# A change to a kernel

A Trainium2 kernel in Tile for eight cores. Each change is traced through the code before it is run; then its result is given, and at the end why.

## The reference

~~~python
import numpy as np
import jax
import jax.numpy as jnp
def _softmax(x, axis=-1):
    return jax.nn.softmax(x, axis=axis)
def _gelu(x):
    return jax.nn.gelu(x, approximate=True)
def _silu(x):
    return jax.nn.silu(x)
def _sigmoid(x):
    return jax.nn.sigmoid(x)
def _layernorm(x, axis=-1, eps=1e-05):
    m = jnp.mean(x, axis=axis, keepdims=True)
    v = jnp.var(x, axis=axis, keepdims=True)
    return (x - m) / jnp.sqrt(v + eps)
def _scatter_add(tgt, idx, src, axis=0):
    return tgt.at[idx].add(src)
def _segment_sum(src, seg, n):
    return jax.ops.segment_sum(src, seg, n)
kernel_name = 'mk_adaln_d1_jaxref_r4_7e2388'
def setup_float32(seed: int=0):
    np.random.seed(seed)
    _w = jnp.asarray
    def _L0_attn_setup():
        import jax, jax.numpy as jnp
        import numpy as np
        EMBED_DIM = 256
        NUM_HEADS = 16
        DEPTH = 12
        HEAD_DIM = EMBED_DIM // NUM_HEADS // 2
        LAMBDA_INIT = float(0.8 - 0.6 * np.exp(-0.3 * DEPTH))
        B, T = (2, 512)
        key = jax.random.key(0)
        ks = jax.random.split(key, 10)
        s = 0.02
        return {'query': jax.random.normal(ks[0], (B, T, EMBED_DIM), jnp.float32), 'Wq': jax.random.normal(ks[1], (EMBED_DIM, EMBED_DIM), jnp.float32) * s, 'Wk': jax.random.normal(ks[2], (EMBED_DIM, EMBED_DIM), jnp.float32) * s, 'Wv': jax.random.normal(ks[3], (EMBED_DIM, EMBED_DIM), jnp.float32) * s, 'Wo': jax.random.normal(ks[4], (EMBED_DIM, EMBED_DIM), jnp.float32) * s, 'lambda_q1': jax.random.normal(ks[5], (HEAD_DIM,), jnp.float32) * 0.1, 'lambda_k1': jax.random.normal(ks[6], (HEAD_DIM,), jnp.float32) * 0.1, 'lambda_q2': jax.random.normal(ks[7], (HEAD_DIM,), jnp.float32) * 0.1, 'lambda_k2': jax.random.normal(ks[8], (HEAD_DIM,), jnp.float32) * 0.1, 'subln_w': jnp.ones((2 * HEAD_DIM,), jnp.float32)}
    _L0_attn_in = _L0_attn_setup()
    def _L0_ffn_setup():
        import jax, jax.numpy as jnp
        import numpy as np
        EPS = 1e-05
        @jax.custom_vjp
        def ste_quantize(w):
            scale = jnp.maximum(jnp.mean(jnp.abs(w)), EPS)
            return jnp.clip(jnp.round(w / scale), -1.0, 1.0)
        def _ste_fwd(w):
            return (ste_quantize(w), None)
        def _ste_bwd(_, g):
            return (g,)
        ste_quantize.defvjp(_ste_fwd, _ste_bwd)
        key = jax.random.key(0)
        k1, k2 = jax.random.split(key)
        x = jax.random.normal(k1, (8, 2048, 256), dtype=jnp.float32)
        weight = jax.random.normal(k2, (256, 256), dtype=jnp.float32) * 0.02
        return {'x': x, 'weight': weight}
    _L0_ffn_in = _L0_ffn_setup()
    _L0_c = _w((lambda *s: np.random.randn(*s).astype(np.float32) * 0.05)(4, 256))
    _L0_wmod = _w((lambda *s: np.random.randn(*s).astype(np.float32) * 0.05)(256, 6 * 256) * 256 ** (-0.5))
    _d = {'L0_attn_query': _L0_attn_in['query'], 'L0_attn_Wq': _L0_attn_in['Wq'], 'L0_attn_Wk': _L0_attn_in['Wk'], 'L0_attn_Wv': _L0_attn_in['Wv'], 'L0_attn_Wo': _L0_attn_in['Wo'], 'L0_attn_lambda_q1': _L0_attn_in['lambda_q1'], 'L0_attn_lambda_k1': _L0_attn_in['lambda_k1'], 'L0_attn_lambda_q2': _L0_attn_in['lambda_q2'], 'L0_attn_lambda_k2': _L0_attn_in['lambda_k2'], 'L0_attn_subln_w': _L0_attn_in['subln_w'], 'L0_ffn_weight': _L0_ffn_in['weight'], 'L0_c': _L0_c, 'L0_wmod': _L0_wmod}
    _x0 = _d['L0_attn_query']
    _d['L0_attn_query'] = jax.random.normal(jax.random.fold_in(jax.random.key(0), 1), (4, 2048, 256), dtype=_x0.dtype)
    del _x0
    return _d
def reference_float32(L0_attn_query, L0_attn_Wq, L0_attn_Wk, L0_attn_Wv, L0_attn_Wo, L0_attn_lambda_q1, L0_attn_lambda_k1, L0_attn_lambda_q2, L0_attn_lambda_k2, L0_attn_subln_w, L0_ffn_weight, L0_c, L0_wmod):
    def _L0_attn_ref(query, Wq, Wk, Wv, Wo, lambda_q1, lambda_k1, lambda_q2, lambda_k2, subln_w):
        import jax, jax.numpy as jnp
        import numpy as np
        EMBED_DIM = 256
        NUM_HEADS = 16
        DEPTH = 12
        HEAD_DIM = EMBED_DIM // NUM_HEADS // 2
        LAMBDA_INIT = float(0.8 - 0.6 * np.exp(-0.3 * DEPTH))
        B, T = (2, 512)
        Bsz, Tt, E = query.shape
        H, hd = (NUM_HEADS, HEAD_DIM)
        scaling = hd ** (-0.5)
        q = jnp.einsum('bte,fe->btf', query, Wq).reshape(Bsz, Tt, 2 * H, hd).transpose(0, 2, 1, 3)
        k = jnp.einsum('bse,fe->bsf', query, Wk).reshape(Bsz, Tt, 2 * H, hd).transpose(0, 2, 1, 3)
        v = jnp.einsum('bse,fe->bsf', query, Wv).reshape(Bsz, Tt, H, 2 * hd).transpose(0, 2, 1, 3)
        q = q * scaling
        scores = jnp.einsum('bhtd,bhsd->bhts', q, k)
        attn_w = jax.nn.softmax(scores.astype(jnp.float32), axis=-1).astype(q.dtype)
        lam1 = jnp.exp(jnp.sum(lambda_q1 * lambda_k1))
        lam2 = jnp.exp(jnp.sum(lambda_q2 * lambda_k2))
        lam = lam1 - lam2 + LAMBDA_INIT
        aw = attn_w.reshape(Bsz, H, 2, Tt, Tt)
        aw = aw[:, :, 0] - lam * aw[:, :, 1]
        attn = jnp.einsum('bhts,bhsd->bhtd', aw, v)
        x32 = attn.astype(jnp.float32)
        normed = (x32 * jax.lax.rsqrt(jnp.mean(x32 * x32, axis=-1, keepdims=True) + 1e-05)).astype(attn.dtype)
        attn = normed * subln_w
        attn = attn * (1.0 - LAMBDA_INIT)
        out = attn.transpose(0, 2, 1, 3).reshape(Bsz, Tt, H * 2 * hd)
        return jnp.einsum('bte,fe->btf', out, Wo)
    def _L0_ffn_ref(x, weight):
        import jax, jax.numpy as jnp
        import numpy as np
        EPS = 1e-05
        @jax.custom_vjp
        def ste_quantize(w):
            scale = jnp.maximum(jnp.mean(jnp.abs(w)), EPS)
            return jnp.clip(jnp.round(w / scale), -1.0, 1.0)
        def _ste_fwd(w):
            return (ste_quantize(w), None)
        def _ste_bwd(_, g):
            return (g,)
        ste_quantize.defvjp(_ste_fwd, _ste_bwd)
        w_ternary = ste_quantize(weight)
        scale = jnp.maximum(jnp.mean(jnp.abs(weight)), EPS)
        return jnp.einsum('bsi,oi->bso', x, w_ternary * scale)
    x = L0_attn_query
    mod = (_silu(L0_c) @ L0_wmod).reshape(L0_c.shape[0], 6, 1, -1)
    sa, ca, ga, sb, cb, gb = (mod[:, 0], mod[:, 1], mod[:, 2], mod[:, 3], mod[:, 4], mod[:, 5])
    ga = (2 * (ga >= 0) - 1) * jnp.maximum(jnp.abs(ga), 0.25)
    gb = (2 * (gb >= 0) - 1) * jnp.maximum(jnp.abs(gb), 0.25)
    h = _layernorm(x, axis=-1) * (1 + ca) + sa
    x = x + ga * _L0_attn_ref(h, L0_attn_Wq, L0_attn_Wk, L0_attn_Wv, L0_attn_Wo, L0_attn_lambda_q1, L0_attn_lambda_k1, L0_attn_lambda_q2, L0_attn_lambda_k2, L0_attn_subln_w)
    h = _layernorm(x, axis=-1) * (1 + cb) + sb
    x = x + gb * _L0_ffn_ref(h, L0_ffn_weight)
    return x
_drawn_inputs = setup_float32
def setup_float32(seed=0):
    import zlib
    import numpy as np
    out = dict(_drawn_inputs(seed))
    spreads = {'L0_attn_subln_w': (1.0, 0.6)}
    factors = {'L0_attn_Wq': 4.673,
     'L0_attn_Wk': 4.588,
     'L0_attn_Wv': 4.17,
     'L0_attn_Wo': 4.221,
     'L0_attn_lambda_q1': 8.0,
     'L0_attn_lambda_k1': 8.0,
     'L0_attn_lambda_q2': 8.0,
     'L0_attn_lambda_k2': 8.0}
    for name, (base, spread) in spreads.items():
        noise = np.random.default_rng([zlib.crc32(name.encode()), seed]).standard_normal(out[name].shape)
        drawn = base * np.exp(spread * noise) if base else spread * noise
        out[name] = jnp.asarray(drawn.astype(out[name].dtype))
    for name, factor in factors.items():
        out[name] = (out[name] * factor).astype(out[name].dtype)
    return out
def setup_inputs():
    return {k: jnp.asarray(v).astype(jnp.bfloat16) for k, v in setup_float32(0).items()}
def reference(**inputs):
    out = reference_float32(**{k: v.astype(jnp.float32) for k, v in inputs.items()})
    return jax.tree.map(lambda v: v.astype(jnp.bfloat16), out)
~~~

## The kernel

This version passes the check below. Parts that the changes do not touch are left out, as marked.

~~~python
import contextlib
from collections import deque
import numpy as np
import concourse.bass as bass
from concourse import mybir
from concourse.libnrt import PhysicalAddress, get_dma_mask_from_physical, logical_to_physical_core_id
from concourse.masks import make_identity
F32 = mybir.dt.float32
BF16 = mybir.dt.bfloat16
I16 = mybir.dt.int16
I32 = mybir.dt.int32
AF = mybir.ActivationFunctionType
ALU = mybir.AluOpType
AX = mybir.AxisListType
LAMBDA_INIT = float(0.8 - 0.6 * np.exp(-0.3 * 12))
EPS = 1e-5
QSCALE = float(8 ** -0.5 * 128.0 * np.log2(np.e))
EXP_SCALE = float(np.log(2.0) / 128.0)
C0 = 2.015625
THETA = float(np.log2(0.33180817732757184))
T_BIAS = float(127 * 128 + 128.0 * THETA)
SUM_LO, SUM_HI = float(2.0 ** -60), float(2.0 ** 100)
def input_shard_spec():
    return {
        "L0_attn_query": (("core_a", "core_b"), None, None),
        "L0_c": (("core_a", "core_b"), None),
    }
def kernel(tc, ins, outs):
# ... lines 29 to 33 left out
    with (
        tc.tile_pool(name="const", bufs=1) as cp,
        tc.tile_pool(name="work", bufs=2) as wp,
        tc.tile_pool(name="epool", bufs=8) as ep,
        tc.tile_pool(name="dpool", bufs=4) as dp,
        contextlib.ExitStack() as stack,
    ):
        PSUM = bass.MemoryType.PSUM
        nc.scalar.preload_act_table_set("natural_log_exp_and_others")
        x_t = [cp.tile([128, 8, 256], BF16, name=f"x{hx}") for hx in range(2)]
        wmod = cp.tile([128, 2, 1536], BF16, name="wmod")
        wmod_v = ins["L0_wmod"][:, :].rearrange("(o p) f -> p o f", p=128)
        cT = cp.tile([128, 2], BF16, name="cT")
        lamv = cp.tile([128, 4, 8], BF16, name="lamv")
        subrow = cp.tile([128, 16], BF16, name="subrow")
        def load_x(hx, j):
            src_off = half * 1024 if hx == 0 else (1 - half) * 1024
            xv = xq[0, bass.ds(src_off, 1024), :].rearrange("(p t) e -> p t e", p=128)
            nc.sync.dma_start(out=x_t[hx][:, 4 * j:4 * j + 4, :], in_=xv[:, 4 * j:4 * j + 4, :])
        def load_w(name, eng):
            t = cp.tile([128, 2, 256], BF16, name="n_" + name)
            eng.dma_start(out=t[:], in_=ins[name][:, :].rearrange("(o p) e -> p o e", p=128))
            return t
# ... lines 57 to 71 left out
        wo_n = load_w("L0_attn_Wo", nc.sync)
        wf_n = load_w("L0_ffn_weight", nc.sync)
        ident = cp.tile([128, 128], BF16, name="ident")
        epsb = cp.tile([128, 1], F32, name="epsb")
        nc.gpsimd.memset(epsb[:], EPS)
        make_identity(nc, ident[:])
        mask4 = cp.tile([128, 4], F32, name="mask4")
        v_t = [cp.tile([128, 4, 16, 32], BF16, name=f"v{sc}") for sc in range(4)]
        v0_t = [cp.tile([128, 4, 16, 32], BF16, name=f"w{sc}") for sc in range(4)]
        ones = cp.tile([128, 128], F32, name="ones")
        def v_pads(sc):
            for vt, one in ((v_t[sc], 1.0), (v0_t[sc], C0)):
                nc.gpsimd.memset(vt[:].bitcast(F32)[:, :, :, 8:16], 0.0)
                nc.gpsimd.memset(vt[:, :, :, 16:17], one)
        mod = cp.tile([128, 12], F32, name="mod")
        opc = cp.tile([128, 4], F32, name="opc")
        silu = cp.tile([128, 2], BF16, name="silu")
        kT = [cp.tile([128, 2, 512], BF16, name=f"kT{sc}") for sc in range(4)]
        qm = [cp.tile([128, 2, 4, 512], BF16, name=f"qm{t}") for t in range(2)]
        xTs = [cp.tile([128, 2, 512], BF16, name=f"xT{sc}") for sc in range(4)]
# ... lines 92 to 94 left out
        def bank(name, tag="d", dt=F32):
            return ps["a"].tile([128, 512 if dt == F32 else 1024], dt, name=name, tag=tag)
        def rstd_of(dst, src, scale):
            nc.scalar.activation(dst, src, AF.Ln, bias=epsb[:, 0:1], scale=scale)
            nc.scalar.activation(dst, dst, AF.Exp, scale=-0.5)
        def mod_part(j0, j1, pmod):
            for j in range(j0, j1):
                for o in range(2):
                    nc.tensor.matmul(pmod[:, j:j + 1], lhsT=wmod[:, o, 128 * j:128 * j + 128],
                                     rhs=silu[:, o:o + 1], start=(o == 0), stop=(o == 1))
            nc.vector.tensor_copy(mod[:, j0:j1], pmod[:, j0:j1])
        def transpose_w(src, pt):
            for o in range(2):
                for e in range(2):
                    nc.tensor.transpose(pt[:, 256 * e + 128 * o:256 * e + 128 * o + 128],
                                        src[:, o, 128 * e:128 * e + 128], ident[:])
        def bn(sc, ts):
            if sc not in lnb:
                lnb[sc] = wp.tile([128, 4, 2], F32, name="mv")
            sts = [wp.tile([128, 6], F32, name="st", bufs=4) for t in ts]
            for t, st in zip(ts, sts):
                nc.vector.bn_stats(out=st[:], in_=x_t[sc // 2][:, (sc % 2) * 4 + t, :])
            for t, st in zip(ts, sts):
                nc.vector.bn_aggr(out=lnb[sc][:, t, :], in_=st[:])
        def ln_rstd(sc):
            mv = lnb[sc]
            rs = wp.tile([128, 4], F32, name="rs")
            rstd_of(rs[:], mv[:, :, 1], 1.0)
            lnb[sc] = (mv, rs)
        def ln_nmr(sc):
            mv, rs = lnb.pop(sc)
            nmr = wp.tile([128, 4], F32, name="nmr")
            nc.vector.scalar_tensor_tensor(out=nmr[:], in0=mv[:, :, 0], scalar=-1.0, in1=rs[:],
                                           op0=ALU.mult, op1=ALU.mult)
            return rs, nmr
        def ln_norm(sc, engs):
            rs, nmr = ln_nmr(sc)
            xh = wp.tile([128, 4, 256], BF16, name="xh")
            for t in range(4):
                engs[t].tensor_scalar(out=xh[:, t, :], in0=x_t[sc // 2][:, (sc % 2) * 4 + t, :],
                                      scalar1=rs[:, t:t + 1], scalar2=nmr[:, t:t + 1],
                                      op0=ALU.mult, op1=ALU.add)
            lnb[sc] = xh
        def x_tr(sc, px0, px1):
            xh = lnb.pop(sc)
            for e, px in ((0, px0), (1, px1)):
                for t in range(4):
                    nc.tensor.transpose(px[:, 128 * t:128 * t + 128], xh[:, t, 128 * e:128 * e + 128], ident[:])
        def x_affine(dst, px, e, k, on_act):
            if on_act:
                nc.scalar.activation(dst, px, AF.Identity, bias=mod[:, 3 * k + e:3 * k + e + 1],
                                     scale=opc[:, k + e:k + e + 1])
            else:
                nc.vector.tensor_scalar(out=dst, in0=px, scalar1=opc[:, k + e:k + e + 1],
                                        scalar2=mod[:, 3 * k + e:3 * k + e + 1], op0=ALU.mult, op1=ALU.add)
        def proj(dst, w, sc, f):
            for e in range(2):
                nc.tensor.matmul(dst, lhsT=w[:, 256 * e + 128 * f:256 * e + 128 * f + 128], rhs=xTs[sc][:, e, :],
                                 start=(e == 0), stop=(e == 1))
        def v_mm(pv, sc, tp):
            for t in range(2):
                for e in range(2):
                    nc.tensor.matmul(pv[:, 256 * t:256 * t + 256],
                                     lhsT=xTs[sc][:, e, 128 * (2 * tp + t):128 * (2 * tp + t) + 128],
                                     rhs=wvT[:, 256 * e:256 * e + 256], start=(e == 0), stop=(e == 1))
            return v_t[sc][:, 2 * tp:2 * tp + 2, :, 0:16], pv[:].rearrange("p (t h d) -> p t h d", t=2, d=16)
        def v0_of(sc):
            nc.gpsimd.tensor_scalar(out=v0_t[sc][:, :, :, 0:16], in0=v_t[sc][:, :, :, 0:16],
                                    scalar1=C0, scalar2=0.0, op0=ALU.mult, op1=ALU.add)
        def mask_q(eng, tch, c, i):
            eng.tensor_scalar(out=qm[tch][:, c, i, :], in0=qts[(tch, c)][:], scalar1=mask4[:, i:i + 1],
                              scalar2=0.0, op0=ALU.mult, op1=ALU.add)
        cf = cp.tile([128, 2], F32, name="cf")
        sg = cp.tile([128, 2], F32, name="sg")
        wkT = cp.tile([128, 512], BF16, name="wkT")
        wqT = cp.tile([128, 512], BF16, name="wqT")
        wvT = cp.tile([128, 512], BF16, name="wvT")
        pool_ops, vec_ops = nc.gpsimd, nc.vector
        ET = mybir.EngineType
        def manual():
            m = tc.manual_schedule(engines={ET.PE, ET.Activation, ET.DVE, ET.Pool})
            m.__enter__()
            return m
        order = [manual()]
        with tc.tile_pool(name="ps_p", bufs=1, space=PSUM) as pp:
            def pbank(name, dt=BF16):
                return pp.tile([128, 1024 if dt == BF16 else 512], dt, name=name)
            ptk, ptq, ptv = pbank("ptk"), pbank("ptq"), pbank("ptv")
            pmod = pbank("pmod0", F32)
            px0, px1 = pbank("px0"), pbank("px1")
            pk, pq = pbank("pk0", F32), pbank("pq0", F32)
            junk = cp.tile([128, 256], F32, name="junk")
            nc.vector.memset(junk[:], 0.0)
            def warm(n):
                for _ in range(n):
                    nc.tensor.matmul(pq[:], lhsT=junk[:, 0:64].bitcast(BF16), rhs=junk[:].bitcast(BF16),
                                     start=True, stop=True)
            warm(9)
            nc.vector.tensor_copy(cf[:], cT[:])
            nc.scalar.activation(sg[:], cf[:], AF.Exp, scale=-1.0)
            nc.vector.tensor_scalar(out=sg[:], in0=sg[:], scalar1=1.0, scalar2=3.0e38, op0=ALU.add, op1=ALU.min)
            nc.vector.reciprocal(out=sg[:], in_=sg[:])
            nc.vector.tensor_mul(silu[:], sg[:], cf[:])
            nc.vector.tensor_reduce(
                out=mask4[:], in_=ident[:].rearrange("p (r i d) -> p i r d", r=4, i=4),
                op=ALU.add, axis=AX.XY)
            nc.vector.tensor_scalar_mul(mask4[:], mask4[:], QSCALE)
            transpose_w(wk_n, ptk)
            nc.scalar.copy(wkT[:], ptk[:, 0:512])
            mod_part(0, 4, pmod)
            warm(6)
            bn(0, range(4))
            transpose_w(wq_n, ptq)
            ln_rstd(0)
            warm(4)
            ln_norm(0, (vec_ops, vec_ops, pool_ops, vec_ops))
            nc.vector.tensor_scalar_add(opc[:, 0:2], mod[:, 2:4], 1.0)
            nc.scalar.copy(wqT[:], ptq[:, 0:512])
            x_tr(0, px0, px1)
            x_affine(xTs[0][:, 0, :], px0[:, 0:512], 0, 0, False)
            x_affine(xTs[0][:, 1, :], px1[:, 0:512], 1, 0, True)
            proj(pk[:], wkT, 0, 0)
            proj(pq[:], wqT, 0, 0)
            nc.scalar.copy(kT[0][:, 0, :], pk[:])
            nc.vector.tensor_scalar_mul(qm[0][:, 0, 0, :], pq[:], mask4[:, 0:1])
            transpose_w(wv_n, ptv)
            nc.scalar.copy(wvT[:], ptv[:, 0:512])
            qts[(0, 0)] = wp.tile([128, 512], BF16, name="qt", bufs=4)
            nc.vector.tensor_copy(qts[(0, 0)][:], pq[:])
            v_pads(0)
            bn(1, range(4))
            every = cp.tile([128, 8, 1024], BF16, name="every")
        ps["a"] = stack.enter_context(tc.tile_pool(name="ps_a", bufs=1, space=PSUM, reuse_waits="tile"))
        ps_s = tc.tile_pool(name="ps_s", bufs=2, space=PSUM, reuse_waits="tile")
        ps["s"] = ps_s.__enter__()
        def prep_items(sc):
            def tr():
                px = bank("px", "d", BF16)
                x_tr(sc, px[:, 0:512], px[:, 512:1024])
                for e in range(2):
                    x_affine(xTs[sc][:, e, :], px[:, 512 * e:512 * e + 512], e, 0, False)
            def k0():
                pk = bank("pk")
                proj(pk[:], wkT, sc, 0)
                nc.vector.tensor_copy(kT[sc][:, 0, :], pk[:])
            return [tr, k0] + v_items(sc)
        def v_items(sc):
            def vv(tp):
                pv = bank("pv")
                nc.vector.tensor_copy(*v_mm(pv, sc, tp))
                if tp == 1:
                    v0_of(sc)
            return [lambda: vv(0), lambda: vv(1)]
        def k1(sc):
            pk = bank("pk")
            proj(pk[:], wkT, sc, 1)
            nc.vector.tensor_copy(kT[sc][:, 1, :], pk[:])
        def q_item(tch, c):
            pq = bank("pq")
            proj(pq[:], wqT, tch, c)
            qts[(tch, c)] = wp.tile([128, 512], BF16, name="qt", bufs=4)
            nc.vector.tensor_copy(qts[(tch, c)][:], pq[:])
        gate = cp.tile([128, 4], F32, name="gate")
        g_abs = cp.tile([128, 4], F32, name="g_abs")
        nlam = cp.tile([128, 1], F32, name="nlam")
        woT = cp.tile([128, 2, 256], BF16, name="woT")
        wfT = cp.tile([128, 2, 256], BF16, name="wfT")
        wo_s = cp.tile([128, 2, 256], BF16, name="wo_s")
        subs = cp.tile([128, 1], F32, name="subs")
        wabs = cp.tile([128, 2, 256], F32, name="wabs")
        wsum = cp.tile([128, 1], F32, name="wsum")
        wsc = cp.tile([128, 1], F32, name="wsc")
        hsc = cp.tile([128, 2], F32, name="hsc")
        gsc = cp.tile([128, 2], F32, name="gsc")
        tpos = cp.tile([128, 2, 256], BF16, name="tpos")
        tneg = cp.tile([128, 2, 256], BF16, name="tneg")
        def w_lam():
            lp = cp.tile([128, 2, 8], F32, name="lp")
            ls = cp.tile([128, 2], F32, name="ls")
            nc.vector.tensor_mul(lp[:, 0, :], lamv[:, 0, :], lamv[:, 1, :])
            nc.vector.tensor_mul(lp[:, 1, :], lamv[:, 2, :], lamv[:, 3, :])
            nc.vector.tensor_reduce(out=ls[:], in_=lp[:], op=ALU.add, axis=AX.X)
            nc.scalar.activation(ls[:], ls[:], AF.Exp)
            nc.vector.tensor_sub(nlam[:], ls[:, 1:2], ls[:, 0:1])
            nc.vector.tensor_scalar_add(nlam[:], nlam[:], -LAMBDA_INIT)
        def w_mod():
            mod_part(4, 12, bank("pmod"))
            nc.vector.tensor_scalar_add(opc[:, 2:4], mod[:, 8:10], 1.0)
        def w_gate():
            for k, j in ((0, 4), (2, 10)):
                g, ab = gate[:, k:k + 2], g_abs[:, k:k + 2]
                nc.vector.scalar_tensor_tensor(out=ab, in0=mod[:, j:j + 2], scalar=-1.0, in1=mod[:, j:j + 2],
                                               op0=ALU.mult, op1=ALU.max)
                nc.vector.tensor_scalar(out=g, in0=mod[:, j:j + 2], scalar1=0.0, scalar2=2.0,
                                        op0=ALU.is_ge, op1=ALU.mult)
            nc.vector.tensor_scalar_max(g_abs[:], g_abs[:], 0.25)
            nc.vector.scalar_tensor_tensor(out=gate[:], in0=gate[:], scalar=-1.0, in1=g_abs[:],
                                           op0=ALU.add, op1=ALU.mult)
        def w_sub():
            sel = cp.tile([128, 16], F32, name="sel")
            nc.vector.tensor_reduce(out=sel[:], in_=ident[:].rearrange("p (j d) -> p d j", d=16),
                                    op=ALU.add, axis=AX.X)
            nc.vector.tensor_mul(sel[:], sel[:], subrow[:])
            nc.vector.tensor_reduce(out=subs[:], in_=sel[:], op=ALU.add, axis=AX.X)
            nc.vector.tensor_scalar_mul(subs[:], subs[:], 1.0 - LAMBDA_INIT)
        def w_o1():
            for o in range(2):
                nc.vector.tensor_scalar_mul(wo_s[:, o, :], wo_n[:, o, :], gate[:, o:o + 1])
        def w_o2():
            pt = bank("pt", "d", BF16)
            transpose_w(wo_s, pt)
            nc.vector.tensor_scalar_mul(woT[:].rearrange("p e f -> p (e f)"), pt[:, 0:512], subs[:, 0:1])
        def w_f1():
            nc.vector.scalar_tensor_tensor(out=wabs[:], in0=wf_n[:], scalar=-1.0, in1=wf_n[:],
                                           op0=ALU.mult, op1=ALU.max)
        def w_f2():
            nc.vector.tensor_reduce(out=wsum[:], in_=wabs[:], op=ALU.add, axis=AX.XY)
        def w_f3():
            pws = bank("pws")
            nc.tensor.matmul(pws[:, 0:1], lhsT=ones[:], rhs=wsum[:], start=True, stop=True)
            nc.vector.tensor_scalar(out=wsc[:], in0=pws[:, 0:1], scalar1=1.0 / 65536.0, scalar2=EPS,
                                    op0=ALU.mult, op1=ALU.max)
            nc.vector.tensor_scalar_mul(hsc[:, 0:1], wsc[:], 0.5)
            nc.vector.tensor_scalar_mul(hsc[:, 1:2], wsc[:], -0.5)
            nc.vector.tensor_scalar_mul(gsc[:], gate[:, 2:4], wsc[:, 0:1])
        def w_f4():
            nc.vector.tensor_scalar(out=tpos[:], in0=wf_n[:], scalar1=hsc[:, 0:1], scalar2=None, op0=ALU.is_gt)
            nc.vector.tensor_scalar(out=tneg[:], in0=wf_n[:], scalar1=hsc[:, 1:2], scalar2=None, op0=ALU.is_lt)
        def w_f5():
            nc.vector.tensor_sub(tpos[:], tpos[:], tneg[:])
        def w_f6():
            for o in range(2):
                nc.vector.tensor_scalar_mul(tpos[:, o, :], tpos[:, o, :], gsc[:, o:o + 1])
        def w_f7():
            pt = bank("pt", "d", BF16)
            transpose_w(tpos, pt)
            nc.vector.tensor_copy(wfT[:].rearrange("p e f -> p (e f)"), pt[:, 0:512])
        def masks2(tch, c, i):
            mask_q(vec_ops, tch, c, i)
            mask_q(vec_ops, tch, c, i + 1)
        yt = [cp.tile([128, 4, 256], BF16, name=f"y{t}") for t in range(2)]
        x2 = cp.tile([128, 4, 256], F32, name="x2")
        an = cp.tile([128, 2, 16, 2, 16], BF16, name="an")
        aT = cp.tile([128, 2, 512], BF16, name="aT")
        recs = [cp.tile([128, 8, 16], F32, name=f"recs{t}") for t in range(2)]
        urgent, bg = deque(), deque()
        pair = {}
        def finish_group(tch, c, i, av):
            ut = wp.tile([128, 16, 32], F32, name="ut", bufs=3)
            nc.vector.transpose(out=ut[:].rearrange("p b d -> p (b d)"), in_=av[:])
            rec = recs[tch][:, 4 * c + i, :]
            def scaled(k):
                un = wp.tile([128, 16, 16], F32, name=f"un{k}")
                nc.vector.tensor_mul(un[:], ut[:, :, 0:16],
                                     pair["rec"].unsqueeze(2).to_broadcast([128, 16, 16]))
                pair[k] = un
            def even():
                nc.vector.reciprocal(out=rec, in_=ut[:, :, 16])
                pair["rec"] = rec
                scaled(0)
            def odd():
                nc.vector.reciprocal(out=rec, in_=ut[:, :, 16])
                rl = wp.tile([128, 16], F32, name="rl")
                nc.vector.tensor_scalar_mul(rl[:], rec, nlam[:, 0:1])
                pair["rec"] = rl[:]
                scaled(1)
            def odd2():
                at = wp.tile([128, 16, 16], F32, name="at")
                nc.vector.tensor_add(at[:], pair[0][:], pair[1][:])
                pair["at"] = at
            def odd3():
                sq = wp.tile([128, 16, 16], F32, name="sq", bufs=1)
                nc.vector.tensor_mul(sq[:], pair["at"][:], pair["at"][:])
                ms = wp.tile([128, 16], F32, name="ms")
                nc.vector.tensor_reduce(out=ms[:], in_=sq[:], op=ALU.add, axis=AX.X)
                pair["ms"] = ms
            def odd4():
                rstd_of(pair["ms"][:], pair["ms"][:], 1.0 / 16.0)
            def odd5():
                nc.vector.tensor_mul(an[:, c, :, i // 2, :], pair["at"][:],
                                     pair["ms"][:].unsqueeze(2).to_broadcast([128, 16, 16]))
            def odd6():
                nc.vector.transpose(out=aT[:, c, :], in_=an[:, c].rearrange("p b i d -> p (b i d)"))
            urgent.extend([even] if i % 2 == 0 else [odd, odd2, odd3, odd4, odd5] + ([odd6] if i == 3 else []))
        flags = [cp.tile([128, 1], I32, name=f"flag{t}") for t in range(2)]
        okc = cp.tile([128, 128], BF16, name="okc")
        oks = cp.tile([128, 2], F32, name="oks")
        okrow = cp.tile([1, 256], F32, name="okrow")
        oktot = cp.tile([1, 1], F32, name="oktot")
        ROWS_OK = 2 * 128.0 * 128.0 - 0.5
        def check_rows(tch):
            rv = recs[tch][:].rearrange("p g b -> p (g b)")
            for k, (bound, op) in enumerate(((1.0 / SUM_HI, ALU.is_ge), (1.0 / SUM_LO, ALU.is_le))):
                nc.vector.tensor_scalar(out=okc[:], in0=rv, scalar1=bound, scalar2=None, op0=op, op1=ALU.add,
                                        accum_out=oks[:, k:k + 1])
        def check_early():
            check_rows(0)
            nc.sync.dma_start(out=okrow[0:1, :], in_=oks[:])
        def check_early2():
            nc.vector.tensor_reduce(out=oktot[:], in_=okrow[:], op=ALU.add, axis=AX.X)
            nc.vector.tensor_scalar(out=flags[0][0:1, :], in0=oktot[:], scalar1=ROWS_OK, scalar2=None, op0=ALU.is_lt)
        def check_late(p):
            for k in range(2):
                nc.tensor.matmul(p[:, 0:1], lhsT=ones[:], rhs=oks[:, k:k + 1], start=(k == 0), stop=(k == 1))
            nc.vector.tensor_scalar(out=flags[1][:], in0=p[:, 0:1], scalar1=ROWS_OK, scalar2=None, op0=ALU.is_lt)
        def guarded(tch, sp, dd):
            coef = cp.tile([128, 2], F32, name=f"coef{tch}")
            m4 = cp.tile([128, 4], F32, name=f"m4_{tch}")
            nmx = cp.tile([128, 1], F32, name=f"nmx{tch}")
            rc = cp.tile([128, 2, 16], F32, name=f"rc{tch}")
            zero = cp.tile([128, 32], BF16, name=f"zero{tch}")
            dg = [t[:].bitcast(F32).rearrange("p e f -> p (e f)") for t in xTs]
            flat = wmod[:].rearrange("p o f -> p (o f)")
            kc, qg = flat[:, 0:2048], flat[:, 2048:2560]
            qs, ks, vs = (flat[:, 2560 + 128 * k:2688 + 128 * k] for k in range(3))
            vg = x_t[1][:].rearrange("p t e -> p (t e)").rearrange("p (s r d) -> p s r d", s=16, r=4)
            ebs = [t[:].rearrange("p e f -> p (e f)") for t in (wo_s, tpos, tneg)]
            ut = wabs[:].rearrange("p e f -> p (e f)").rearrange("p (b d) -> p b d", d=32)
            un, at, sq = (t[:].bitcast(F32).rearrange("p o e -> p (o e)").rearrange("p (b d) -> p b d", d=16)
                          for t in (wk_n, wq_n, wv_n))
            nc.vector.memset(coef[:, 0:1], 1.0)
            nc.vector.tensor_copy(coef[:, 1:2], nlam[:])
            nc.vector.memset(zero[:], 0.0)
            with tc.For_i(0, 2) as c, tc.For_i(0, 2) as ii:
                for sc in range(4):
                    nc.vector.tensor_copy(kc[:, 512 * sc:512 * sc + 512],
                                          kT[sc][:].rearrange("p c s -> p (c s)")[:, bass.ds(c * 512, 512)])
                    for r in range(4):
                        nc.vector.tensor_copy(
                            vg[:, 4 * sc:4 * sc + 4, r, :],
                            v_t[sc][:].rearrange("p s h d -> p s (h d)")[:, :, bass.ds(c * 256 + ii * 32 + 64 * r, 32)])
                nc.vector.memset(at, 0.0)
                with tc.For_i(0, 2) as j:
                    nc.vector.tensor_copy(qg, qm[tch][:].rearrange("p c i t -> p (c i t)")[
                        :, bass.ds(c * 2048 + ii * 1024 + j * 512, 512)])
                    with tc.For_i(0, 4) as tt:
                        nc.vector.tensor_copy(qs, qg[:, bass.ds(tt * 128, 128)])
                        for r in range(4):
                            rows = slice(32 * r, 32 * r + 32)
                            for sc in range(4):
                                nc.tensor.matmul(sp[sc % 3], lhsT=qs[rows, :], rhs=kc[rows, 512 * sc:512 * sc + 512],
                                                 start=True, stop=True)
                                nc.vector.tensor_reduce(out=m4[:, sc:sc + 1], in_=sp[sc % 3], op=ALU.max, axis=AX.X)
                            nc.vector.tensor_reduce(out=nmx[:], in_=m4[:], op=ALU.max, axis=AX.X, negate=True)
                            nc.vector.tensor_scalar_mul(dg[r][:, bass.ds(tt * 128, 128)], ident[:], nmx[:, 0:1])
                    for r in range(4):
                        nc.tensor.matmul(dd[32 * r:32 * r + 32, :], lhsT=zero[:], rhs=qg, start=True, stop=False,
                                         skip_group_check=True)
                    with tc.For_i(0, 16) as s:
                        nc.vector.tensor_copy(ks, kc[:, bass.ds(s * 128, 128)])
                        nc.vector.tensor_copy(vs, vg[:, bass.ds(s, 1), :, :].rearrange("p s r d -> p (s r d)"))
                        for r in range(4):
                            rows = slice(32 * r, 32 * r + 32)
                            p, eb = sp[r % 3], ebs[r % 3]
                            nc.tensor.matmul(p, lhsT=ks[rows, :], rhs=qg[rows, :],
                                             start=True, stop=False)
                            nc.tensor.matmul(p, lhsT=ones[:], rhs=dg[r], start=False, stop=True)
                            nc.scalar.activation(eb, p, AF.Exp, scale=EXP_SCALE)
                            nc.tensor.matmul(dd[rows, :], lhsT=vs[:, 32 * r:32 * r + 32],
                                             rhs=eb, start=False, stop=False, skip_group_check=True)
                    for r in range(4):
                        nc.tensor.matmul(dd[32 * r:32 * r + 32, :], lhsT=zero[:], rhs=qg, start=False, stop=True,
                                         skip_group_check=True)
                    nc.vector.transpose(out=ut.rearrange("p b d -> p (b d)"), in_=dd)
                    nc.vector.reciprocal(out=rc[:, 0, :], in_=ut[:, :, 16])
                    nc.vector.tensor_scalar_mul(rc[:, 0, :], rc[:, 0, :], coef[:, bass.ds(j, 1)])
                    nc.vector.tensor_mul(un, ut[:, :, 0:16], rc[:, 0, :].unsqueeze(2).to_broadcast([128, 16, 16]))
                    nc.vector.tensor_add(at, at, un)
                nc.vector.tensor_mul(sq, at, at)
                nc.vector.tensor_reduce(out=rc[:, 1, :], in_=sq, op=ALU.add, axis=AX.X)
                rstd_of(rc[:, 1, :], rc[:, 1, :], 1.0 / 16.0)
                nc.vector.tensor_mul(an[:, bass.ds(c, 1), :, bass.ds(ii, 1), :].rearrange("p c b i d -> p (c b) (i d)"),
                                     at, rc[:, 1, :].unsqueeze(2).to_broadcast([128, 16, 16]))
            for c in range(2):
                nc.vector.transpose(out=aT[:, c, :], in_=an[:, c].rearrange("p b i d -> p (b i d)"))
        def epi_items(tch):
            mv = {}
            def po(t):
                p = bank("po")
                for k in range(2):
                    for e in range(2):
                        nc.tensor.matmul(p[:, 256 * k:256 * k + 256],
                                         lhsT=aT[:, e, 128 * (t + k):128 * (t + k) + 128], rhs=woT[:, e, :],
                                         start=(e == 0), stop=(e == 1))
                nc.vector.tensor_tensor(out=x2[:, t:t + 2, :], in0=p[:].rearrange("p (t f) -> p t f", t=2),
                                        in1=x_t[0][:, 4 * tch + t:4 * tch + t + 2, :], op=ALU.add)
            def stats(t):
                if t == 0:
                    mv["mv"] = wp.tile([128, 4, 2], F32, name="mv")
                st = wp.tile([128, 6], F32, name="st", bufs=4)
                nc.vector.bn_stats(out=st[:], in_=x2[:, t, :])
                nc.vector.bn_aggr(out=mv["mv"][:, t, :], in_=st[:])
            def scal():
                lnb["x2"] = mv["mv"]
                ln_rstd("x2")
            def scal2():
                mv["rs"], mv["nmr"] = ln_nmr("x2")
                mv["xh"] = wp.tile([128, 4, 256], BF16, name="xh")
            def norm(t):
                nc.vector.tensor_scalar(out=mv["xh"][:, t, :], in0=x2[:, t, :],
                                        scalar1=mv["rs"][:, t:t + 1], scalar2=mv["nmr"][:, t:t + 1],
                                        op0=ALU.mult, op1=ALU.add)
            def tr():
                lnb["x2"] = mv["xh"]
                px = bank("px", "d", BF16)
                x_tr("x2", px[:, 0:512], px[:, 512:1024])
                mv["xT"] = wp.tile([128, 2, 512], BF16, name="xT", bufs=1)
                for e in range(2):
                    x_affine(mv["xT"][:, e, :], px[:, 512 * e:512 * e + 512], e, 2, False)
            def pf(t):
                p = bank("pf")
                for k in range(2):
                    for e in range(2):
                        nc.tensor.matmul(p[:, 256 * k:256 * k + 256],
                                         lhsT=mv["xT"][:, e, 128 * (t + k):128 * (t + k) + 128], rhs=wfT[:, e, :],
                                         start=(e == 0), stop=(e == 1))
                nc.vector.tensor_tensor(out=yt[tch][:, t:t + 2, :], in0=p[:].rearrange("p (t f) -> p t f", t=2),
                                        in1=x2[:, t:t + 2, :], op=ALU.add)
            return ([(2, lambda: po(0)), (1, lambda: po(2))] + [(0, lambda t=t: stats(t)) for t in range(4)]
                    + [(0, scal), (0, scal2)] + [(0, lambda t=t: (norm(t), norm(t + 1))) for t in (0, 2)]
                    + [(1, tr), (1, lambda: pf(0)), (1, lambda: pf(2))])
        def epi_last(tch, pt, accs):
            pxs = [pt.tile([128, 1024], BF16, name=f"pxl{t}") for t in range(2)]
            def part(t, e, start, stop):
                nc.tensor.matmul(accs[t], lhsT=aT[:, e, 128 * t:128 * t + 128], rhs=woT[:, e, :],
                                 start=start, stop=stop)
            def early():
                for t in range(4):
                    nc.tensor.matmul(accs[t], lhsT=ident[:], rhs=x_t[0][:, 4 * tch + t, :], start=True, stop=False)
                    part(t, 0, False, False)
            def late():
                for t in range(4):
                    part(t, 1, False, True)
                xh = wp.tile([128, 4, 256], BF16, name="xh")
                xT = wp.tile([128, 2, 512], BF16, name="xT", bufs=1)
                mv = wp.tile([128, 4, 2], F32, name="mv")
                rs = wp.tile([128, 4], F32, name="rs")
                nmr = wp.tile([128, 4], F32, name="nmr")
                def a(t):
                    st = wp.tile([128, 6], F32, name="st", bufs=4)
                    nc.vector.bn_stats(out=st[:], in_=accs[t])
                    nc.vector.bn_aggr(out=mv[:, t, :], in_=st[:])
                    rstd_of(rs[:, t:t + 1], mv[:, t, 1:2], 1.0)
                def b(t):
                    nc.vector.scalar_tensor_tensor(out=nmr[:, t:t + 1], in0=mv[:, t, 0:1], scalar=-1.0,
                                                   in1=rs[:, t:t + 1], op0=ALU.mult, op1=ALU.mult)
                    nc.scalar.activation(xh[:, t, :], accs[t], AF.Identity, bias=nmr[:, t:t + 1],
                                         scale=rs[:, t:t + 1])
                    if t >= 2:
                        pxs.append(bank("pxl", "da"[t - 2], BF16))
                    for e in range(2):
                        nc.tensor.transpose(pxs[t][:, 128 * e:128 * e + 128],
                                            xh[:, t, 128 * e:128 * e + 128], ident[:])
                def c(t):
                    for e in range(2):
                        x_affine(xT[:, e, 128 * t:128 * t + 128], pxs[t][:, 128 * e:128 * e + 128], e, 2, False)
                    for e in range(2):
                        nc.tensor.matmul(accs[t], lhsT=xT[:, e, 128 * t:128 * t + 128], rhs=wfT[:, e, :],
                                         start=False, stop=(e == 1), skip_group_check=True)
                def d(t):
                    nc.scalar.copy(yt[tch][:, t, :], accs[t])
                for k in range(7):
                    for fn, lag in ((a, 0), (b, 1), (c, 2), (d, 3)):
                        if 0 <= k - lag < 4:
                            fn(k - lag)
            return early, late
        def send(tch):
            halves = range(2)
            with tc.collective(replica_groups=[list(range(8))], shared_outs=[every[:]], sems=2,
                               alternate_barrier_sems=True) as cc:
                for arm in tc.SwitchCoreId([ET.Pool]):
                    rank = arm.logical % 8
                    phys = [logical_to_physical_core_id(arm.logical - rank + r, arm.node_id_4 & 1, trn_type="TRN2")
                            for r in range(8)]
                    masks = [get_dma_mask_from_physical(phys[r], phys[0]) for r in range(8)]
# ... lines 570 to 587 left out
        def run_guarded(tch, sp, dd):
            unsafe = nc.values_load(flags[tch][0:1, 0:1], min_val=0, max_val=1)
            with tc.If(unsafe > 0):
                guarded(tch, sp, dd)
        steps = []
        first = [(s, r) for s in range(16) for r in range(4)]
        for j in range(0, 64, 3):
            steps.append((0, 0, 0, first[j:j + 3], None))
        n_first = len(steps)
        groups = [(tch, c, i) for tch in range(2) for c in range(2) for i in range(4)][1:]
        LAST = groups[-1]
        todo = {}
        def next_step(with_dve):
            if not todo:
                if not groups:
                    return None
                key = groups.pop(0)
                dve = deque((s, (s + 1) % 4 if key == LAST and s >= 10 else key[2]) for s in range(16))
# ... lines 606 to 609 left out
            while len(mine) < 3 and dve:
                mine.append(dve.popleft())
            step = (*todo["key"], mine, dve.popleft() if with_dve and dve else None)
            if not act and not dve:
                todo.clear()
            return step
        LAG = 6
# ... lines 617 to 621 left out
        def s_mm(dst, tch, c, i, s, r):
            nc.tensor.matmul(dst, lhsT=kT[s // 4][32 * r:32 * r + 32, c, 128 * (s % 4):128 * (s % 4) + 128],
                             rhs=qm[tch][32 * r:32 * r + 32, c, i, :], start=True, stop=True)
        def act_scores(n):
            tch, c, i, items, dv = steps[n]
            sp = ps["s"].tile([128, 3, 512], F32, name="sp", tag="s")
            for k, (s, r) in enumerate(items):
                s_mm(sp[:, k, :], tch, c, i, s, r)
            return sp
        def act_exp(n, sp):
            m = len(steps[n][3])
            et = ep.tile([128, 3, 512], BF16, name="et")
            nc.scalar.activation(et[:, 0:m, :], sp[:, 0:m, :], AF.Exp, scale=EXP_SCALE)
            ex[n] = et
        def dve_scores(n):
            tch, c, i, items, dv = steps[n]
            sd = bank("sd")
            s_mm(sd[:], tch, c, i, *dv)
            return sd
        def dve_exp(n, sd):
            if "t" not in dve_t:
                dve_t["t"] = dp.tile([128, 2, 512], I16, name="ti", bufs=2)
                dve_t["who"] = []
            k = len(dve_t["who"])
            dve_t["who"].append(n)
            nc.vector.tensor_scalar(out=dve_t["t"][:, k, :], in0=sd[:], scalar1=T_BIAS, scalar2=0.0,
                                    op0=ALU.add, op1=ALU.max)
            return k == 1
        def dve_powers(on_dve):
            ti, who = dve_t.pop("t"), dve_t.pop("who")
            m = len(who)
            fi = dp.tile([128, 2, 512], I16, name="fi", bufs=2)
            nc.vector.tensor_scalar(out=fi[:, 0:m, :], in0=ti[:, 0:m, :], scalar1=0x7F, scalar2=0x3F80,
                                    op0=ALU.bitwise_and, op1=ALU.bitwise_or)
            gi = dp.tile([128, 2, 512], I16, name="gi")
            qq = dp.tile([128, 2, 512], BF16, name="qq")
            def square(eng):
                eng.tensor_tensor(out=qq[:, 0:m, :], in0=ti[:, 0:m, :].bitcast(BF16),
                                  in1=fi[:, 0:m, :].bitcast(BF16), op=ALU.mult)
            if on_dve:
                square(nc.vector)
            nc.vector.tensor_scalar(out=gi[:, 0:m, :], in0=ti[:, 0:m, :], scalar1=0x7F80, scalar2=None,
                                    op0=ALU.bitwise_and)
            if not on_dve:
# ... lines 666 to 669 left out
        def av_mm(n, s, r, lhs, rhs, more=False):
            tch, c, i = key = steps[n][0:3]
            if key not in avs:
                avs[key] = bank("av", "a")
                left[key] = [16] * 4
            first = left[key][r] == 16 and not more
            if not more:
                left[key][r] -= 1
            stop = left[key][r] == 0 and (more or lhs is v_t)
            nc.tensor.matmul(avs[key][32 * r:32 * r + 32, :],
                             lhsT=lhs[s // 4][:, s % 4, (16 * c + 4 * r + i) // 2, :],
                             rhs=rhs, start=first, stop=stop)
        def av_act(n):
            for k, (s, r) in enumerate(steps[n][3]):
                av_mm(n, s, r, v_t, ex[n][:, k, :])
            del ex[n]
        def av_dve(n):
            if steps[n][4] is not None:
                g, qv = dve_t.pop(n)
                av_mm(n, *steps[n][4], v0_t, g)
                av_mm(n, *steps[n][4], v_t, qv, True)
        def av_done(n):
            key = steps[n][0:3]
            if left[key] == [0] * 4:
                left[key] = None
                finish_group(*key, avs[key])
                if key == (0, 1, 3):
                    bg.extend([(0, check_early)] + [(0, lambda: None)] * 2 + [(0, check_early2)]
                              + [(0, lambda: None)] * 2 + [(3, None)])
                    bg.extend(epi_items(0))
                    bg.append((0, send0))
        def send0():
            dve_t["pool_busy"] = now[0] + 8
            send(0)
        now = [0]
        P, V = pool_ops, vec_ops
        p1, p2, p3 = prep_items(1), prep_items(2), prep_items(3)
        v0i = v_items(0)
        def bn_at(sc, t):
            return lambda: bn(sc, (t,))
        def rstd_at(sc):
            return lambda: ln_rstd(sc)
        def norm_at(sc):
            return lambda: ln_norm(sc, (P, P, P, P))
# ... lines 714 to 747 left out
        def plan(n):
            if n >= n_first and not todo:
                ends.add(n + LAG)
            lag = 2 if n < n_first else LAG
            if steps[n][0:3] == LAST:
                state.setdefault("last", n)
                act_at.setdefault(n + max(2, LAG - (n - state["last"]) // 2), []).append(n)
            else:
                act_at.setdefault(n + lag, []).append(n)
            dve_at.setdefault(n + lag, []).append(n)
        def avs_of(n):
            for m in act_at.pop(n, []):
                av_act(m)
            for m in dve_at.pop(n, []):
                av_dve(m)
                av_done(m)
        state = {}
        n = 0
        while True:
            if n >= n_first:
# ... lines 768 to 771 left out
                step = next_step(not wants)
                if step is None:
                    break
                steps.append(step)
            plan(n)
            now[0] = n
            sp = act_scores(n)
            free = n > n_first and steps[n - 1][4] is None
            sd = dve_scores(n - 1) if n > n_first and not free else None
            act_exp(n, sp)
            busy = dve_exp(n - 1, sd) if sd is not None else False
            avs_of(n)
            if busy:
# ... lines 785 to 789 left out
            elif not busy:
                if bg and bg[0][0] == 3:
                    bg.popleft()
                    sp3 = ps["s"].tile([128, 3, 512], F32, name="sp", tag="s")
# ... lines 794 to 798 left out
                elif bg and not bg[0][0]:
                    bg.popleft()[1]()
            state["free"] = n >= n_first and steps[n][4] is None
            n += 1
        n_steps = n
        ps_s.__exit__(None, None, None)
        pt = stack.enter_context(tc.tile_pool(name="ps_t", bufs=1, space=PSUM, reuse_waits="tile"))
        if steps[n_steps - 1][4] is not None:
            dve_exp(n_steps - 1, dve_scores(n_steps - 1))
        if "t" in dve_t:
            dve_powers(True)
        assert not bg and not urgent
        accs = [pt.tile([128, 512], F32, name=f"acc{t}") for t in range(4)]
# ... lines 812 to 822 left out
        late()
        order[0].__exit__(None, None, None)
        send(1)
~~~

## The check

Each version is built for the chip and then run in the instruction-level simulator with its race detector on. The run must end, and the outputs must be finite and agree with the reference within bounds. A version can fail by a data race, a semaphore race, a deadlock, NaN or inf, wrong values, a read of memory that it has not written, or a refusal by the build. The simulator fills memory that was never written with NaN and refuses most reads of bytes that still belong to an earlier tile. Tile gives a tile its slot at its first write; tiles of one tag take their slots in the order in which the code first writes them, while other ready work may be reordered; a deadlock over slots is found when the kernel is built. The race detector takes semaphore waits and drains, with what follows from them, as order. Queue order serves between TensorE's matmuls and transposes, except in the row-tile case below; on another engine it does not order a compute instruction's write after an earlier compute instruction's read, whatever the distance. It also counts as data races, when nothing orders them, two engines on one PSUM bank and 32-partition quadrant, reads included; two matmuls from different row tiles of one tiling mode into one bank and quadrant; and two Pool instructions in which different Q7 cores both read or both write the same 16 partitions, the cores being counted from each operand's start partition. A wait on an engine's compute instruction covers its earlier compute instructions. Most reads of SBUF or PSUM bytes last written under another tensor's name are refused, padding included.

## Change 1, to the kernel above

~~~diff
--- before.py
+++ after.py
@@ -319,7 +319,7 @@
             nc.vector.tensor_scalar_mul(gsc[:], gate[:, 2:4], wsc[:, 0:1])
         def w_f4():
             nc.vector.tensor_scalar(out=tpos[:], in0=wf_n[:], scalar1=hsc[:, 0:1], scalar2=None, op0=ALU.is_gt)
-            nc.vector.tensor_scalar(out=tneg[:], in0=wf_n[:], scalar1=hsc[:, 1:2], scalar2=None, op0=ALU.is_lt)
+            nc.vector.tensor_scalar(out=tneg[:], in0=wf_n[:], scalar1=hsc[:, 1:2], scalar2=None, op0=ALU.is_gt)
         def w_f5():
             nc.vector.tensor_sub(tpos[:], tpos[:], tneg[:])
         def w_f6():
@@ -392,11 +392,11 @@
             nc.sync.dma_start(out=okrow[0:1, :], in_=oks[:])
         def check_early2():
             nc.vector.tensor_reduce(out=oktot[:], in_=okrow[:], op=ALU.add, axis=AX.X)
-            nc.vector.tensor_scalar(out=flags[0][0:1, :], in0=oktot[:], scalar1=ROWS_OK, scalar2=None, op0=ALU.is_lt)
+            nc.vector.tensor_scalar(out=flags[0][0:1, :], in0=oktot[:], scalar1=ROWS_OK, scalar2=None, op0=ALU.is_gt)
         def check_late(p):
             for k in range(2):
                 nc.tensor.matmul(p[:, 0:1], lhsT=ones[:], rhs=oks[:, k:k + 1], start=(k == 0), stop=(k == 1))
-            nc.vector.tensor_scalar(out=flags[1][:], in0=p[:, 0:1], scalar1=ROWS_OK, scalar2=None, op0=ALU.is_lt)
+            nc.vector.tensor_scalar(out=flags[1][:], in0=p[:, 0:1], scalar1=ROWS_OK, scalar2=None, op0=ALU.is_gt)
         def guarded(tch, sp, dd):
             coef = cp.tile([128, 2], F32, name=f"coef{tch}")
             m4 = cp.tile([128, 4], F32, name=f"m4_{tch}")
~~~

### Trace

1. The diff, hunk by hunk.
   - `w_f4`: the compare that writes `tneg` ([128,2,256] BF16, SBUF) turns from `is_lt` to `is_gt` against `hsc[:, 1:2]`.
   - `check_early2`: the compare that writes `flags[0][0:1, :]` (I32) from `oktot` turns from `is_lt` to `is_gt` against `ROWS_OK`.
   - `check_late`: the same turn for `flags[1][:]`, read from the PSUM column `p[:, 0:1]`.
   - No shape, tag, bank, semaphore or engine changes.

2. Legality. `ALU.is_gt` already stands one line above, in `tpos[:] ... op0=ALU.is_gt`, with a pointer scalar, bf16 in and bf16 out. With an immediate, F32 in and I32 out, the replaced `is_lt` had the same form, and `check_rows` uses `is_ge` with an immediate. The operands are in the same memories as before, so nothing here makes an operand illegal.

3. `w_f4` by number. `hsc[:, 0:1]` is `wsc*0.5` and `hsc[:, 1:2]` is `wsc*-0.5`. With scale s, three weights are taken: +s, 0, -s.
   - Before: `tpos` = 1, 0, 0 and `tneg` = 0, 0, 1; `w_f5` forms 1, 0, -1, the ternary weight.
   - After: `tneg` asks whether w > -s/2, giving 1, 1, 0. `w_f5` forms `tpos - tneg` = 0, -1, 0.

   Is there a later line that restores the value? `w_f6` multiplies `tpos` by `gsc[:, o:o + 1]`, and `w_f7` transposes it into `wfT`. Neither adds a constant. The correct form would have been a sum minus one, `tpos + tneg - 1`; `w_f5` still subtracts. So `wfT` holds minus the indicator of the middle band, scaled by gate and s.

4. Does the difference reach the output with enough size? `pf` and `c(t)` multiply the normalised `xT` by `wfT` and add the result to `x2` or `accs`. In the reference, gb is at least 0.25 in magnitude. `L0_ffn_weight` is normal with deviation 0.02, so s is about 0.016. The band |w| < 0.008 holds about 31% of the entries, and the other 69% should have been ±1.
   - Intended term per output: 256 entries, about 177 nonzero, h of unit size: 0.25 * 0.016 * sqrt(177), about 0.053.
   - Computed term: about 79 entries of -1: 0.25 * 0.016 * sqrt(79), about 0.036, over disjoint entries.
   - The error has deviation near 0.25 * 0.016 * sqrt(256), about 0.064, against outputs of size near 1 or more.

   The bounds are not printed. An error of 0.06 on every element is several bf16 roundings (about 0.004 to 0.008 near 1 to 2), and it wipes out the FFN branch. The 0.25 floor on the gates in the reference keeps that branch visible. This points to wrong values.

5. The flags. `check_rows` counts, over 128 entries per partition, the reciprocals at or above 1/SUM_HI and those at or below 1/SUM_LO. If all pass, `oks` is 128 in both columns, so the total is 2 * 128 * 128 = 32768. `ROWS_OK` is 32767.5.
   - Before: 32768 < 32767.5 gives 0, the guarded path is skipped.
   - After: 32768 > 32767.5 gives 1, so `run_guarded` enters `guarded` when rows are safe, and skips it when they are not.

   So for safe inputs the fallback runs for whichever halves call `run_guarded`; those calls are in omitted lines.

6. Does entering `guarded` break something first? It recomputes `an` and `aT` with a maximum subtracted, which is mathematically the same softmax. It is code the builder already traces in both versions, inside `tc.If`, so the build is not altered. It reuses `wmod`, `x_t[1]`, `wo_s`, `tpos`, `tneg`, `wabs`, `wk_n`, `wq_n`, `wv_n` and `xTs` as scratch. Their full-size writers come before the reads: `kc` by the four copies over `sc`, `vg` by 4 by 4 copies, `dg[r]` by four `tt` trips, `at` by memset. `ut` is written by the transpose of `dd`. `vg` takes 32 columns of `v_t`, which `v_pads` and `v_mm` fill between them, as seen for `sc` 0. The callers' PSUM arguments `sp` and `dd` are omitted, so their banks cannot be checked. Tile places the semaphores in either arm. Run time grows: 2*2*2*16*4 inner score tiles per half, each with three matmuls, which ends.

7. Is there a NaN from the changed `wfT`? Its values are 0 or minus a finite scale; the sum with `x2` stays finite. No reader of `tneg` sees unwritten bytes, since the same full tile is written.

8. Weighing. The flag flip is, as far as the printed lines show, a costly detour through an equivalent softmax, with some risk from unseen callers. The certain fault on every schedule is `w_f4`: the ternary weight becomes 0, -1, 0 where it should be 1, 0, -1, and no printed line compensates. The forecast is finite outputs that differ from the reference.

Verdict before the run: it gives wrong values (chance of passing: 3 in 100).

### Result

The version gave wrong values.

~~~text
AssertionError: relative error 6.075328e-02 > 2e-2
assert 0.060753280071444746 < 0.02
~~~

## Trying a fix

Step 3 found it: the relative error 6.075328e-02, over the bound 2e-2, follows from `tneg` with `is_gt`, which `w_f5` still subtracts. The repair forms `tpos - 1 + tneg` there. The flags of step 5 have the same slip, mended in `run_guarded`, their printed reader.

~~~diff
--- before.py
+++ after.py
@@ -322,5 +322,6 @@
             nc.vector.tensor_scalar(out=tneg[:], in0=wf_n[:], scalar1=hsc[:, 1:2], scalar2=None, op0=ALU.is_gt)
         def w_f5():
-            nc.vector.tensor_sub(tpos[:], tpos[:], tneg[:])
+            nc.vector.scalar_tensor_tensor(out=tpos[:], in0=tpos[:], scalar=-1.0, in1=tneg[:],
+                                           op0=ALU.add, op1=ALU.add)
         def w_f6():
             for o in range(2):
@@ -587,6 +588,6 @@
                                   in_=every[:, 1:8, 512 * h:512 * h + 512].rearrange("p r (t f) -> p r t f", t=2))
         def run_guarded(tch, sp, dd):
-            unsafe = nc.values_load(flags[tch][0:1, 0:1], min_val=0, max_val=1)
-            with tc.If(unsafe > 0):
+            safe = nc.values_load(flags[tch][0:1, 0:1], min_val=0, max_val=1)
+            with tc.If(safe < 1):
                 guarded(tch, sp, dd)
         steps = []
~~~

For weights +s, 0 and -s the new `w_f5` gives 1, 0 and -1, all exact in bf16. A weight equal to -s/2 would become -1, but the fp32 scale makes such a tie improbable. Safe rows give 32768 > 32767.5, flag 1, so `guarded` is skipped as in the kernel above. No tile or engine is added. The remaining risk is another reader of `flags` in left-out lines, and the form of the new condition; both are small. Chance of passing: 93 in 100.

The patched version passed the check.

The pass confirms that `tpos - 1 + tneg` cures the weights with all three `is_gt` compares kept; the patched version was not run on a chip. The `run_guarded` hunk was never run alone, so its need for this check is not proven, and another reader of `flags` in left-out lines stays a guess. The patch gives up only a tie at -s/2, which becomes -1. By the same arithmetic, subtracting `tneg` from 1 in `w_f4` would serve too; that form was not run.

## Why change 1 failed

The rule is the code's own arithmetic, matched to the reference's `round(w / scale)` clipped to ±1: `w_f5` may subtract `tneg` only while `tneg` marks the weights below -s/2. Before the change `is_lt` gave that mask. A chip would compute the same wrong weights, since the compare does what it says; that follows from the code and was not run on a chip.

The trace in hindsight. Steps 3 and 4 decided it: the three-weight table and the estimated error of 0.064 against outputs near 1, which is of the size that the check reported, though the check's measure need not be the same.

The patched version mends the weights and the branch together, so it does not settle the open doubt of steps 5 and 6, whether the turned flags do harm in this check. By step 5's arithmetic the turned flags alone send safe rows into the guarded path and let unsafe rows skip it, so the mend is due even if this check would pass without it. The callers of `run_guarded` and the banks behind `sp` and `dd` are in left-out lines, as step 6 says.

To carry over. When a compare that builds a ternary or masked weight is turned round, run one value from each band through the compare and the line that combines the masks, and look for a later line that undoes the turn. Do the same for a turned flag and the branch that reads it.
